# A change to a kernel

A Trainium2 kernel in raw Bass. Each change is traced through the code before it is run; then its result is given, and at the end why.

## The inputs

From the reference program:

~~~python
kernel_name = 'mk_gnn_preln_d1_gnn_r64_b75b6d'
_drawn_inputs = setup_inputs
def setup_inputs(seed: int=0):
    np.random.seed(seed)
    _w = jnp.asarray
    def _rec_inputs():
        import jax
        import jax.numpy as jnp
        _gk = jax.random.key(seed)
        x = -0.000202 + 1 * jax.random.normal(jax.random.fold_in(_gk, 1), (100000, 128), jnp.float32)
        src = jax.random.randint(jax.random.fold_in(_gk, 2), (50000,), 0, 100000, jnp.int32)
        dst = jax.random.randint(jax.random.fold_in(_gk, 3), (50000,), 0, 100000, jnp.int32)
        _o = jnp.argsort(dst, stable=True)
        src = src[_o]
        dst = dst[_o]
        edge_type_4 = jax.random.randint(jax.random.fold_in(_gk, 12), (50000,), 0, 4, jnp.int32)
        return (x, src, dst, edge_type_4)
    x, src, dst, edge_type_4 = _rec_inputs()
    def _L0_gnn_setup():
        import jax, jax.numpy as jnp
        import numpy as np
        N_NODES = 50000
        N_EDGES = 10000
        HIDDEN = 128
        EDGE_TYPES = 4
        key = jax.random.key(seed)
        ks = jax.random.split(key, 12)
        H, T = (HIDDEN, EDGE_TYPES)
        s1 = 1.0 / np.sqrt(2 * H)
        s2 = 1.0 / np.sqrt(H)
        return {'x': jax.random.normal(ks[0], (N_NODES, H), dtype=jnp.float32), 'edge_index': jax.random.randint(ks[1], (2, N_EDGES), 0, N_NODES, dtype=jnp.int64), 'edge_type': jax.random.randint(ks[2], (N_EDGES,), 0, T, dtype=jnp.int64), 'W1': jax.random.uniform(ks[3], (T, 2 * H, H), jnp.float32, -s1, s1), 'b1': jax.random.uniform(ks[4], (T, H), jnp.float32, -s1, s1), 'W2': jax.random.uniform(ks[5], (T, H, H), jnp.float32, -s2, s2), 'b2': jax.random.uniform(ks[6], (T, H), jnp.float32, -s2, s2), 'W_ih': jax.random.uniform(ks[7], (3 * H, H), jnp.float32, -s2, s2), 'W_hh': jax.random.uniform(ks[8], (3 * H, H), jnp.float32, -s2, s2), 'b_ih': jax.random.uniform(ks[9], (3 * H,), jnp.float32, -s2, s2), 'b_hh': jax.random.uniform(ks[10], (3 * H,), jnp.float32, -s2, s2)}
    _L0_gnn_all = _L0_gnn_setup()
    _L0_gnn_in = {k: v for k, v in _L0_gnn_all.items() if k in ('W1', 'b1', 'W2', 'b2', 'W_ih', 'W_hh', 'b_ih', 'b_hh')}
    del _L0_gnn_all
    return {'x': x, 'src': src, 'dst': dst, 'edge_type_4': edge_type_4, 'L0_gnn_W1': _L0_gnn_in['W1'], 'L0_gnn_b1': _L0_gnn_in['b1'], 'L0_gnn_W2': _L0_gnn_in['W2'], 'L0_gnn_b2': _L0_gnn_in['b2'], 'L0_gnn_W_ih': _L0_gnn_in['W_ih'], 'L0_gnn_W_hh': _L0_gnn_in['W_hh'], 'L0_gnn_b_ih': _L0_gnn_in['b_ih'], 'L0_gnn_b_hh': _L0_gnn_in['b_hh']}
def setup_inputs(seed=0):
    import zlib
    import numpy as np
    out = dict(_drawn_inputs(seed))
    spreads = {}
    factors = {'L0_gnn_b1': 27.024, 'L0_gnn_b2': 6.062, 'L0_gnn_b_hh': 4.909, 'L0_gnn_b_ih': 2.683}
    for name, (base, spread) in spreads.items():
        noise = np.random.default_rng([zlib.crc32(name.encode()), seed]).standard_normal(out[name].shape)
        drawn = base * np.exp(spread * noise) if base else spread * noise
        out[name] = jnp.asarray(drawn.astype(out[name].dtype))
    for name, factor in factors.items():
        out[name] = (out[name] * factor).astype(out[name].dtype)
    return out
~~~

## The kernel

This version passes the check below. Parts that the changes do not touch are left out, as marked.

~~~python
from contextlib import ExitStack
import concourse.bass as bass
from concourse import mybir
F32 = mybir.dt.float32
F32R = mybir.dt.float32r
I32 = mybir.dt.int32
ALU = mybir.AluOpType
ACT = mybir.ActivationFunctionType
AX_X = mybir.AxisListType.X
P = 128
D = 128
TYPES = 4
TILES = 4
GROUP = TILES * P
HALF = GROUP // 2
WIN = 64
EPS = 1e-5
RSQRT_SEED = 0x5F3759DF
CAP_TILES = 102
CAP = CAP_TILES * P
UNITS = 2 * CAP_TILES
PITCH = 272
ROW = 2 * D + 1
TAG = 2 * D
UNROLL = 8
HEAD = 64
LAG = 20
AHEAD = 7
MARGIN = 5
PIECES = (32, 16, 8)
LONGEST = PIECES[0]
VALUE_BITS = 17
KEY_ONE = 1 << 29
PICK_OPS = 22
SPAN = (1 << 12) - 1
WRITE_FROM = 16
WRITE_EVERY = 4
WRITE_HEAD = 112
LIST_HEAD = 128
LN_COLS = 32
LN_ROOTS = 12
def groups_of(rows):
    return -(-rows // GROUP)
def due(value):
    return not isinstance(value, int) or value > 0
def within(g, count):
    return not isinstance(g, int) or 0 <= g < count
def uses(g, slot, ring, inc):
    return (g - slot) * (inc // ring) + inc
def pipeline(nc, eng, last, loop_end, step, head=HEAD):
    for i in range(0, head):
        step(i, i % UNROLL)
    with nc.Fori(head, loop_end - UNROLL + 1, UNROLL, engines=[eng.engine], hint_back_edge=True) as i:
        for j in range(UNROLL):
            step(i + j, j)
    for i in range(loop_end, last + 1):
        step(i, i % UNROLL)
def gnn_layer(nc, x, edge_rows, dst_cols, dst_flat, types, W1, b1, W2, b2, WihT, WhhT, b_ih, b_hh, out):
    NODES = x.shape[0]
    NG = groups_of(NODES)
    EG = edge_rows.shape[1]
    ECOLS = EG * TILES
    EROWS = ECOLS * P
    SEGMENTS = -(-ECOLS // P)
    BOUNDS = 2 * NG
    BP = BOUNDS // 4
    LAST = NG - 1 + LAG + 2
    LOOP_END = (UNITS - 2) // UNROLL * UNROLL
    JUNK = TYPES * CAP
    WRITES = SEGMENTS * TYPES * 2 * len(PIECES)
    lists = nc.dram_tensor("lists", (JUNK + WRITES * P * LONGEST, 2), I32, kind="Internal").ap()
    DENSE = TYPES * CAP
    MROWS = DENSE + NG * GROUP
    messages = nc.dram_tensor("messages", (MROWS, PITCH), F32, kind="Internal").ap()
    node_sums = nc.dram_tensor("node_sums", (NG * GROUP + P, D), F32, kind="Internal").ap()
    starts_dram = nc.dram_tensor("starts", (P * 16,), I32, kind="Internal").ap()
    ctx = ExitStack()
    with ctx:
        def sb(name, shape, dt=F32):
            return ctx.enter_context(nc.sbuf_tensor(name, shape, dt))
        def sem(name):
            return ctx.enter_context(nc.semaphore(name))
# ... lines 83 to 112 left out
        picks = sb("picks", [P, (SEGMENTS - 1) * TYPES, 2, 2 * LONGEST], I32)
        rows_now = sb("rows_now", [P, UNROLL, 2, 2], I32)
        bound_i = sb("bound_i", [P, 4], I32)
        bound = sb("bound", [P, 4])
# ... lines 117 to 139 left out
        e_r = sb("e_r", [P, 2, 2 * P])
        e_msg = sb("e_msg", [P, UNROLL, 2, 260], F32R)
        bn = sb("bn", [P, 2, LN_COLS, 3])
        half_var = sb("half_var", [P, LN_COLS])
# ... lines 144 to 167 left out
        def borrow(buffer, at, width):
            return buffer.rearrange("p r w -> p (r w)")[:, at:at + width]
# ... lines 170 to 184 left out
        b2_two, b2_hi, b2_lo, b2_parts = (
            e_msg[:].rearrange("p r t w -> p (r t w)")[:, at * TYPES * D:(at + 1) * TYPES * D] for at in range(4))
        b2_two, b2_parts = b2_two.bitcast(F32), b2_parts.bitcast(F32)
        ends = n_d[:].rearrange("p r w -> p (r w)").bitcast(I32).rearrange("p (k e c) -> p k e c", k=SEGMENTS, e=2)
# ... lines 189 to 195 left out
        key_level = borrow(n_h[:], 7 * P, P).bitcast(I32)
        early = e_msg[:].rearrange("p r t w -> p (r t w)")[:, UNROLL // 2 * 520:].bitcast(F32)
        picks_0 = early[:, 0:4 * P].bitcast(I32).rearrange("p (t s w) -> p t s w", t=TYPES, s=2)
        real, kind_rows = early[:, 6 * P:7 * P], early[:, 7 * P:8 * P]
# ... lines 200 to 202 left out
        ROW_COLS = 2 * len(PIECES) * TYPES
# ... lines 204 to 239 left out
        bank = [ctx.enter_context(nc.psum_tensor(f"bank{b}", [P, GROUP], F32)) for b in range(8)]
# ... lines 241 to 305 left out
        e_gathered = [sem(f"e_gathered{s}") for s in range(UNROLL)]
        e_stored = [sem(f"e_stored{s}") for s in range(UNROLL)]
        ln_vared = sem("ln_vared")
        ln_seeded = sem("ln_seeded")
        ln_ops = sem("ln_ops")
        ln_rooted = sem("ln_rooted")
        ln_shifted = sem("ln_shifted")
        n_stats = sem("n_stats")
        e_tagged = sem("e_tagged")
        e_normed = sem("e_normed")
        e_turned = sem("e_turned")
# ... lines 317 to 348 left out
        N_WEIGHTS = 8
        N_SPLITS = 3
        NODE_TILES = NG * TILES
        LN_LAST = max(UNITS, NG - 1 + LAG - 8)
        LN_END = LN_LAST
        GENERAL_STEP = 16
        CHECK_STEP = 14
        block = ctx.enter_context(nc.Block())
        TAIL = NODES - (NG - 1) * GROUP
        parts = [(k, min(P, TAIL - k * P)) for k in range(TILES) if TAIL > k * P]
        def unit_rows(table, q, pair_):
            two = table[2 * pair_ * CAP:2 * (pair_ + 1) * CAP, :].rearrange("(t c) w -> c t w", t=2)
            return two[bass.ds((q - pair_) * (P // 2), P), :, :]
        def segment_of(q):
            return min(SEGMENTS - 1, -(-(q // 2 + 1 + MARGIN) // (P // TILES)) - 1)
        seg_rows = [min(P, ECOLS - k * P) for k in range(SEGMENTS)]
        @block.sync
        def _(sp):
            def load_segment(k):
                rows = slice(0, seg_rows[k])
                flat = slice(k * P * P, k * P * P + seg_rows[k] * P)
                sp.dma_start(type_rows[rows, k, :], types[0, flat].rearrange("(c p) -> c p", p=P)).then_inc(s_rows[k], 16)
                sp.dma_start(ends[rows, k, 1, :], dst_flat[flat].rearrange("(c p) -> c p", p=P)).then_inc(s_rows[k], 16)
# ... lines 372 to 383 left out
            sp.dma_start(bhh[:], b_hh).then_inc(s_weights, 16)
            sp.dma_start(b1_cols[:], b1.rearrange("t p -> p t"), allow_slow_non_contiguous=True).then_inc(s_weights, 16)
            sp.dma_start(b2_two[:], b2.rearrange("(a t) o -> a (t o)", a=1).to_broadcast([P, TYPES * D])
                         ).then_inc(s_weights, 16)
            def load_rows(q, m):
                s = m % UNROLL
                sp.dma_start(rows_now[:, s], unit_rows(lists, q, m % 2)).then_inc(l_loaded[s], 16)
            def wait_listed(k, pair_):
                sp.wait_ge(l_listed[k][pair_], 2 * len(PIECES) * 16)
            for q in range(2):
                wait_listed(0, q)
                load_rows(q, q)
            for n in range(2):
                sp.dma_start(pairs[:, n, :], dst_flat[n:n + EROWS].rearrange("(p c) -> p c", p=P)
                             ).then_inc(s_pairs, 16)
            def starts_and_general(i):
                if i == 7:
                    sp.wait_ge(s_starts_i, 1)
                    sp.dma_start(starts_dram.rearrange("(p c) -> p c", p=P), starts_i[:]).then_inc(s_starts_out, 16)
                    sp.wait_ge(s_starts_out, 16)
                    for n in range(2):
                        sp.dma_start(starts_two[:, n, :], starts_dram[4 * n:4 * n + 16 * BP]
                                     .rearrange("(p c) -> p c", p=BP)).then_inc(s_starts_two, 16)
                    sp.dma_start(starts[:], starts_dram[0:4 * BOUNDS].rearrange("(a n) -> a n", a=1)
                                 ).then_inc(s_starts, 16)
                if i == GENERAL_STEP:
                    sp.wait_ge(s_general, 1)
                    with sp.If(sp.value_load(general[:], min_val=0, max_val=1) > 0):
                        for k in range(SEGMENTS):
                            sp.dma_start(type_rows[0:seg_rows[k], k, :],
                                         types[0, k * P * P:k * P * P + seg_rows[k] * P].rearrange("(c p) -> c p", p=P)
                                         ).then_inc(g_typed, 16)
                        sp.wait_ge(g_blank, 1)
                        with sp.Fori(0, NODE_TILES) as n:
                            sp.dma_start(node_sums[bass.ds(n * P, P), :], g_zero).then_inc(g_cleared, 16)
                        sp.dma_start(node_sums[NG * GROUP:NG * GROUP + P, :], g_zero).then_inc(g_cleared, 16)
                        sp.wait_ge(g_scattered, 16 * ECOLS)
                        sp.dma_start(g_row_in, node_sums[0:P, :]).then_inc(g_loaded, 16)
                        with sp.Fori(0, NODE_TILES) as n:
                            sp.wait_ge(g_split, n + 1)
                            sp.dma_start(messages[bass.ds(n * P + DENSE, P), 0:ROW],
                                         g_row_out[:, 0:ROW]).then_inc(g_stored, 16)
                            sp.wait_ge(g_stored, 16 * n + 16)
                            sp.dma_start(g_row_in, node_sums[bass.ds(n * P + P, P), :]).then_inc(g_loaded, 16)
                        sp.wait_ge(g_starts, 1)
                    sp.wait_ge(s_starts, 16)
            def step(i, m):
                q, s = i + 2, (m + 2) % UNROLL
                if within(q, UNITS):
                    if isinstance(i, int):
                        if segment_of(q) > segment_of(q - 2):
                            wait_listed(segment_of(q), q % 2)
                        if due(q - 7):
                            sp.wait_ge(e_tagged, q - 7)
                    load_rows(q, m + 2)
                if isinstance(i, int) and i == LIST_HEAD - 1:
                    for k in range(segment_of(q) + 1, SEGMENTS):
                        for pair_ in range(2):
                            wait_listed(k, pair_)
                if isinstance(i, int):
                    starts_and_general(i)
                g, s = i - LAG + 2, (m - LAG + 2) % 4
                if within(g, NG):
                    firsts = nc.values_load_multi_w_load_instructions(
                        starts[0:1, bass.ds(8 * g, 8)], engines=[mybir.EngineType.SP],
                        min_val=0, max_val=MROWS - WIN, skip_runtime_bounds_check_because=
                        "check_inputs flags any start past its list's last window, and general_sums replaces them all")[1]
                    if isinstance(g, int):
                        for q in range(0 if g == 0 else min(g + AHEAD, UNITS), min(g + AHEAD + 1, UNITS)):
                            sp.wait_ge(e_stored[q % UNROLL], uses(q, q % UNROLL, UNROLL, 16))
                    else:
                        q, qs = g + AHEAD, (m - LAG + 2 + AHEAD) % UNROLL
                        sp.wait_ge(e_stored[qs], uses(q, qs, UNROLL, 16))
                    if isinstance(g, int) and due(g - 3):
                        sp.wait_ge(n_summed, g - 3)
                    for half in range(2):
                        for t in range(TYPES):
                            at = t % 2 * WIN
                            if half == 1 and t == 3 and within(g + LAG - 6, UNITS):
                                sp.wait_ge(e_tagged, g + LAG - 6)
                            sp.dma_start(n_win[at:at + WIN, s, 2 * half + t // 2, 0:ROW].bitcast(F32),
                                         messages[bass.ds(firsts[4 * half + t], WIN), 0:ROW]
                                         ).then_inc(n_windowed[s], 16)
            pipeline(nc, sp, LAST, LOOP_END, step, LIST_HEAD)
            for s in range(4):
                last = (NG - 1 - s) // 4 * 4 + s
                extra = 16 * (len(parts) - 1) if last == NG - 1 else 0
                sp.wait_ge(n_stored[s], uses(last, s, 4, 16) + extra)
        @block.gpsimd
        def _(pool):
            G = nc.gpsimd
            G.iota(iota_i[:], pattern=[[1, HALF]], base=0, channel_multiplier=0)
            G.iota(part_i[:], pattern=[[0, 1]], base=0, channel_multiplier=1)
            G.iota(spread_rows.rearrange("p (a n k) -> p a n k", a=3, k=2), pattern=[[0, 3], [1, TYPES * CAP // P // 3], [0, 2]],
                   base=0, channel_multiplier=0).then_inc(s_spread, 1)
            G.iota(spare_i[:, 0:SEGMENTS * ROW_COLS], pattern=[[P * LONGEST, SEGMENTS * ROW_COLS]], base=JUNK,
                   channel_multiplier=LONGEST)
            G.iota(list_base_i, pattern=[[CAP, TYPES]], base=0, channel_multiplier=0)
            G.iota(base_i[:], pattern=[[HALF, 2 * NG]], base=0, channel_multiplier=0)
            G.iota(bound_i[:], pattern=[[HALF, 4]], base=0, channel_multiplier=4 * HALF)
            G.iota(limit_i[:], pattern=[[0, 16]], base=(AHEAD + 1) // 2 * P, channel_multiplier=P)
            G.iota(bound_line_i, pattern=[[HALF, 4 * P]], base=0, channel_multiplier=0)
            G.memset(three_halves[:], 1.5)
            G.memset(g_power[:], -0.5).then_inc(s_iota, 1)
            def write_half(h):
                job, side = h // 2, h % 2
                k, t = job // TYPES, job % TYPES
                rows = slice(0, seg_rows[k])
                source = (picks_0[rows, t, side, :] if k == 0 else picks[rows, job - TYPES, side, :])
                for z, size in enumerate(PIECES):
                    at = 2 * (LONGEST - size) if side else 0
                    written = l_listed[k][t // 2] if side else l_left[job % 2]
                    G.indirect_dma_start(lists, bass.IndirectOffsetOnAxis(ap=list_rows[rows, k, z, side, t:t + 1], axis=0),
                                         source[:, at:at + 2 * size], None).then_inc(written, 16)
            def wait_half(h):
                job, side = h // 2, h % 2
                pool.wait_ge(s_pick, PICK_OPS * (job + 1))
                pool.wait_ge(s_rowed, 1 if job < TYPES else SEGMENTS)
                if side:
                    pool.wait_ge(l_left[job % 2], (job // 2 + 1) * len(PIECES) * 16)
            def gather(q, m, ends_):
                s = m % UNROLL
                for end in ends_:
                    for t in range(2):
                        G.indirect_dma_start(e_x[:, s, 2 * end + t, :], None, x,
                                             bass.IndirectOffsetOnAxis(ap=rows_now[:, s, t, end:end + 1], axis=0)
                                             ).then_inc(e_gathered[s], 16)
            def transfers_may_start(turn):
                pool.wait_ge(l_gated, turn)
                G.tensor_tensor(gate_word[:, 0:1], g_power[0:1, 0:1], g_power[0:1, 0:1], ALU.add).then_inc(l_gated, 1)
            def general_sums():
                pool.wait_ge(s_general, 1)
                with pool.If(pool.value_load(general[:], min_val=0, max_val=1) > 0):
                    pool.wait_ge(g_cleared, 16 * (NODE_TILES + 1))
                    G.tensor_tensor(gate_word[:, 1:2], g_power[0:1, 0:1], g_power[0:1, 0:1], ALU.add).then_inc(g_gated, 1)
                    with pool.Fori(0, ECOLS) as c:
                        pool.wait_ge(g_indexed, c + 1)
                        pool.wait_ge(g_gated, 3 * c + 1)
                        G.tensor_tensor(gate_word[:, 1:2], g_power[0:1, 0:1], g_power[0:1, 0:1], ALU.add).then_inc(g_gated, 1)
                        for end in range(2):
                            G.indirect_dma_start(g_x[:, end, :], None, x,
                                                 bass.IndirectOffsetOnAxis(ap=g_idx[:, end:end + 1], axis=0)
                                                 ).then_inc(g_xed, 16)
                        G.indirect_dma_start(g_sum, None, node_sums,
                                             bass.IndirectOffsetOnAxis(ap=g_idx[:, 2:3], axis=0)).then_inc(g_fetched, 16)
                        pool.wait_ge(g_vared, c + 1)
                        G.tensor_tensor(g_rstd[:], g_var[:], g_power[:], ALU.pow).then_inc(g_rooted, 1)
                        pool.wait_ge(g_summed, c + 1)
                        pool.wait_ge(g_gated, 3 * c + 2)
                        G.tensor_tensor(gate_word[:, 1:2], g_power[0:1, 0:1], g_power[0:1, 0:1], ALU.add).then_inc(g_gated, 1)
                        G.indirect_dma_start(node_sums, bass.IndirectOffsetOnAxis(ap=g_idx[:, 2:3], axis=0),
                                             g_sum, None).then_inc(g_scattered, 16)
                        pool.wait_ge(g_scattered, 16 * c + 16)
                        pool.wait_ge(g_gated, 3 * c + 3)
                        G.tensor_tensor(gate_word[:, 1:2], g_power[0:1, 0:1], g_power[0:1, 0:1], ALU.add).then_inc(g_gated, 1)
            pool.wait_ge(s_iota, 1)
            G.tensor_tensor(gate_word[:, 0:1], g_power[0:1, 0:1], g_power[0:1, 0:1], ALU.add).then_inc(l_gated, 1)
            pool.wait_ge(s_padded, 16)
            for h in range(2 * TYPES):
                wait_half(h)
                transfers_may_start(h + 1)
                write_half(h)
            def relative_tags(g, m):
                s = m % 4
                if not within(g, NG):
                    return
                if isinstance(g, int) and g == 0:
                    pool.wait_ge(s_bases, 1)
                pool.wait_ge(n_windowed[s], uses(g, s, 4, 128))
                if due(g - 1):
                    pool.wait_ge(n_seled, g - 1)
                G.tensor_tensor(n_rel[:, s % 2, :].rearrange("p (h k) -> p h k", h=2),
                                n_win[:, s, :, TAG].bitcast(F32).rearrange("p (h k) -> p h k", h=2),
                                base[:, bass.ds(2 * g, 2)].unsqueeze(2).to_broadcast([P, 2, 2]), ALU.add).then_inc(n_reled, 1)
            def inverse_roots(i, m):
                first = i - 5
                if m % 4 != 1 or not within(first, LN_END):
                    return
                slot = (m - 5) % UNROLL // 4
                made = [0]
                def linked(ins, count=1):
                    made[0] += count
                    ins.then_inc(ln_ops, count)
                    pool.wait_ge(ln_ops, first * (LN_ROOTS // 4) + made[0])
                pool.wait_ge(ln_seeded, first + 4)
                for old, new in ((root, root2), (root2, root), (root, None)):
                    linked(G.tensor_tensor(root_t[:], old[:], old[:], ALU.mult))
                    linked(G.tensor_tensor(root_u[:], root_t[:], half_var[:], ALU.mult))
                    linked(G.tensor_tensor(root_t[:], three_halves[:], root_u[:], ALU.subtract), 1 if new is not None else 2)
                    if new is not None:
                        linked(G.tensor_tensor(new[:], root_t[:], old[:], ALU.mult))
                if due(first - 4):
                    pool.wait_ge(e_normed, first - 4)
                if due(first - LAG + 5):
                    pool.wait_ge(n_normed, first - LAG + 5)
                G.tensor_tensor(rstd[:, slot, :], root_t[:], root[:], ALU.mult).then_inc(ln_rooted, 4)
            def half_of(i):
                if not isinstance(i, int) or i < WRITE_FROM or (i - WRITE_FROM) % WRITE_EVERY:
                    return None
                h = 2 * TYPES + (i - WRITE_FROM) // WRITE_EVERY
                return h if h < 2 * TYPES * SEGMENTS else None
            def step(i, m):
                h = half_of(i)
                if within(i, UNITS):
                    pool.wait_ge(l_loaded[m % UNROLL], uses(i, m % UNROLL, UNROLL, 16))
                    if due(i - 7):
                        pool.wait_ge(e_normed, i - 7)
                if h is not None:
                    wait_half(h)
                transfers_may_start(i + 1 + 2 * TYPES)
                if within(i, UNITS):
                    gather(i, m, (0,))
                relative_tags(i - LAG + 1, m - LAG + 1)
                if within(i, UNITS):
                    gather(i, m, (1,))
                if h is not None:
                    write_half(h)
                inverse_roots(i, m)
                if isinstance(i, int) and i == 3:
                    pool.wait_ge(s_rank_i, 1)
                    for b in range(4):
                        for k, table in enumerate((dst_flat[0:EROWS], types[0, :])):
                            G.indirect_dma_start(found[:, k, b, :], None, table.rearrange("(c p) -> c p", p=P),
                                                 bass.IndirectOffsetOnAxis(ap=rank_i[:, b:b + 1], axis=0)
                                                 ).then_inc(s_found, 16)
                if isinstance(i, int) and i == GENERAL_STEP:
                    general_sums()
            pipeline(nc, pool, LAST, LOOP_END, step, WRITE_HEAD)
        @block.vector
        def _(dve):
            V = nc.vector
            chain = [0]
            def link(ins):
                chain[0] += 1
                ins.then_inc(s_prep, 1)
                dve.wait_ge(s_prep, chain[0])
            def begin():
                V.memset(counted[:], 0.0)
                V.memset(first_f[:], 0.0)
                V.memset(last_f[:], 0.0)
                V.memset(turn_mask[:], 0)
                V.memset(odd[:], 0.0)
                V.memset(bn[:], 0.0)
                V.memset(ones128[:], 1.0)
                dve.wait_ge(s_iota, 1)
                link(V.tensor_copy(part[:], part_i[:]))
                link(V.tensor_copy(iota[:], iota_i[:]))
                V.tensor_scalar(above_r[:], iota[:, 0:P], part[:], None, ALU.is_gt)
                V.tensor_copy(ones_r[:], ones128[:])
                V.tensor_scalar(value_mask[:], part_i[:], 0.0, float((1 << VALUE_BITS) - 1), ALU.mult, ALU.add)
                V.tensor_scalar(level_mask[:], part_i[:], 0.0, float(SPAN << VALUE_BITS), ALU.mult, ALU.add)
                V.tensor_copy(spare_rows, spare_rows_i)
                V.tensor_copy(list_base, list_base_i)
                link(V.tensor_scalar(ident[:], iota[:, 0:P], part[:], None, ALU.is_equal))
                V.tensor_tensor(turn_mask[:, 1:2], value_mask[:], level_mask[:], ALU.bitwise_or)
            def count_segment(k):
                rows = slice(0, seg_rows[k])
                dve.wait_ge(s_rows[k], 32)
                link(V.tensor_scalar(real[rows, :], ends[rows, k, 1, :], float(NODES), None, ALU.is_lt))
                link(V.scalar_tensor_tensor(out=kind_rows[rows, :], in0=type_rows[rows, k, :], scalar=1.0,
                                            in1=real[rows, :], op0=ALU.add, op1=ALU.mult))
                for t in range(TYPES):
                    ins = V.tensor_scalar(masks[rows, k, t, :], kind_rows[rows, :], float(t + 1), None, ALU.is_equal)
                link(ins)
                V.memset(counted[rows, k, TYPES:], 1.0)
                link(V.tensor_reduce(counted[rows, k, 0:TYPES], masks[rows, k, :, :].bitcast(F32), AX_X, ALU.add))
                V.tensor_copy(counted_r[:, k, :], counted[:, k, :]).then_inc(s_counted, 1)
            def turn_sources():
                dve.wait_ge(s_edges, 16)
                V.tensor_copy(src_f.rearrange("p (g j) -> p g j", j=TILES), edge_cols[:, :, 0:TILES]).then_inc(s_src, 1)
# ... lines 654 to 694 left out
                def after(n):
                    dve.wait_ge(s_pick, PICK_OPS * job + n)
# ... lines 697 to 730 left out
            def keep_records():
                dve.wait_ge(s_dst, 16)
                V.tensor_copy(dst_f[:], dst_i[:])
                for k in range(2):
                    V.tensor_copy(records[:, :, k:k + 1].rearrange("p (g j) a -> p g (j a)", j=TILES),
                                  edge_cols[:, :, k * TILES:(k + 1) * TILES])
# ... lines 737 to 766 left out
            def rank_bounds():
                V.tensor_copy(bound[:], bound_i[:])
                link(V.tensor_copy(bound_line, bound_line_i))
                for k in range(SEGMENTS):
                    rows = slice(0, seg_rows[k])
                    ins = V.tensor_scalar(passed[rows, k, :], bound_line[rows, :], last_f[rows, k:k + 1], None, ALU.is_gt)
                ins.then_inc(s_passed, 1)
                dve.wait_ge(s_ranked, 1)
                link(V.tensor_copy(ranked[:], bank[3][:, 0:4 * (TYPES + 1)].rearrange("p (b t) -> p b t", b=4)))
                V.tensor_scalar(rank_i[:], ranked[:, :, TYPES], float(ECOLS - 1), None, ALU.min).then_inc(s_rank_i, 1)
            def list_totals():
                link(V.tensor_copy(listed[:], bank[3][:, 64:64 + SEGMENTS * TYPES].rearrange("p (k t) -> p k t", k=SEGMENTS)))
                for k in range(1, SEGMENTS):
                    link(V.tensor_tensor(listed[:, k, :], listed[:, k, :], listed[:, k - 1, :], ALU.add))
            def find_starts():
                dve.wait_ge(s_found, 16 * 8)
                link(V.tensor_copy(found_f, found))
                link(V.tensor_tensor(smaller, found_f[:, 0], bound[:].unsqueeze(2).to_broadcast([P, 4, P]), ALU.is_lt))
                for t in range(TYPES):
                    link(V.scalar_tensor_tensor(out=mine, in0=found_f[:, 1], scalar=float(t), in1=smaller,
                                                op0=ALU.is_equal, op1=ALU.mult))
                    link(V.tensor_reduce(count[:, :, t:t + 1].rearrange("p b a -> p (b a)"), mine, AX_X, ALU.add))
                    link(V.scalar_tensor_tensor(out=starts_f[:, :, t], in0=ranked[:, :, t], scalar=float(t * CAP),
                                                in1=count[:, :, t], op0=ALU.add, op1=ALU.add))
                V.tensor_copy(starts_i[:], starts_f[:].rearrange("p b t -> p (b t)")).then_inc(s_starts_i, 1)
# ... lines 792 to 830 left out
            def general_sums():
                dve.wait_ge(s_general, 1)
                with dve.If(dve.value_load(general[:], min_val=0, max_val=1) > 0):
# ... lines 834 to 885 left out
                    with dve.Fori(0, NODE_TILES) as n:
                        dve.wait_ge(g_loaded, 16 * n + 16)
                        V.tensor_copy(g_row_out[:, 0:D].bitcast(F32R), g_row_in)
                        V.tensor_copy(g_row_out[:, TAG:ROW], g_tag[:]).then_inc(g_blank, 1)
                        dve.wait_ge(g_blank, 2 * n + 3)
                        V.tensor_scalar(g_tag[:], g_tag[:], float(P), None, ALU.add).then_inc(g_blank, 1)
# ... lines 892 to 899 left out
            def tile_pair_stats(slot, col, rows):
                return V.bn_stats(bn[:, slot, col:col + 2, :].rearrange("p k c -> p (k c)"),
                                  rows.rearrange("p t d -> p d t"))
            def edge_stats(q, m):
                s, r = m % UNROLL, m % 4
                dve.wait_ge(e_gathered[s], uses(q, s, UNROLL, 64))
                for k in range(0, 4, 2):
                    last = tile_pair_stats(s // 4, 8 * r + k, e_x[:, s, k:k + 2, :])
                return last
            def node_stats(g, m, batch_m):
                s, r, slot = m % UNROLL, batch_m % 4, batch_m % UNROLL // 4
                tail = isinstance(g, int) and g == NG - 1
                dve.wait_ge(n_loaded[s], uses(g, s, UNROLL, 16) + (16 * (len(parts) - 1) if tail else 0))
                for k in range(0, TILES, 2):
                    last = tile_pair_stats(slot, 8 * r + 4 + k,
                                           n_x[:, s, k * D:(k + 2) * D].rearrange("p (t d) -> p t d", t=2))
                return last
            def ln_part(i, m, place):
                third = m % 4
                first = i - third - 4
                if third == 3 or not within(first, LN_END):
                    return
                slot = (m - third - 4) % UNROLL // 4
                if (third, place) == (0, 5):
                    dve.wait_ge(n_stats, min(i, LN_LAST) if isinstance(i, int) else i)
                    if due(first):
                        dve.wait_ge(ln_rooted, first)
                    V.tensor_scalar(half_var[:], bn[:, slot, :, 2], 0.5 / D, 0.5 * EPS, ALU.mult, ALU.add
                                    ).then_inc(ln_vared, 4)
                elif (third, place) == (0, 7):
                    dve.wait_ge(ln_vared, first + 4)
                    V.tensor_scalar(root[:].bitcast(I32), half_var[:].bitcast(I32), -0.5, float(RSQRT_SEED - (1 << 22)),
                                    ALU.mult, ALU.add).then_inc(ln_seeded, 4)
                elif (third, place) == (2, 3):
                    dve.wait_ge(ln_rooted, first + 4)
                    V.scalar_tensor_tensor(out=shift[:, slot, :], in0=bn[:, slot, :, 1], scalar=-1.0, in1=rstd[:, slot, :],
                                           op0=ALU.mult, op1=ALU.mult).then_inc(ln_shifted, 4)
            def step(i, m):
                g, s = i - LAG - 2, (m - LAG - 2) % 4
                if within(g, NG):
                    dve.wait_ge(n_back, g + 1)
                    if due(g - 3):
                        dve.wait_ge(n_stored[s], uses(g - 4, s, 4, 16))
                    V.tensor_tensor(n_out[:, s, :], n_xh[:, s, :], bank[BHN][:], ALU.subtract).then_inc(n_outed, 1)
                q, s = i - 10, (m - 10) % UNROLL
                if within(q, UNITS):
                    dve.wait_ge(e_high, q + 1)
                    V.tensor_tensor(e_msg[:, s, :, D:2 * D],
                                    bank[BE1][:, message_part].rearrange("p (t d) -> p t d", t=2),
                                    e_msg[:, s, :, 0:D].bitcast(F32), ALU.subtract).then_inc(e_low, 1)
                ln_part(i, m, 0)
                g, s = i - LAG + 1, (m - LAG + 1) % 4
                if within(g, NG):
                    dve.wait_ge(n_reled, g + 1)
                    if due(g - 1):
                        dve.wait_ge(n_summed, g - 1)
                    for k in range(4):
                        ins = V.tensor_scalar(n_sel[:, s % 2, k, :], iota[:], n_rel[:, s % 2, k:k + 1], None, ALU.is_equal)
                    ins.then_inc(n_seled, 1)
                ln_part(i, m, 1)
                last = None
                if within(i - 1, UNITS):
                    last = edge_stats(i - 1, m - 1)
                g, s = i - LAG, (m - LAG) % 2
                if within(g, NG):
                    dve.wait_ge(n_red, g + 1)
                    dve.wait_ge(n_gate_hn, g + 1)
                    if due(g - 1):
                        dve.wait_ge(n_ned, g - 1)
                    V.scalar_tensor_tensor(out=n_t[:, s, :], in0=bank[BHN][:], scalar=bhh[:, 2:3], in1=n_r[:, s, :],
                                           op0=ALU.add, op1=ALU.mult).then_inc(n_ted, 1)
                ln_part(i, m, 2)
                g, s = i - LAG + 1, (m - LAG + 1) % UNROLL
                if within(g, NG):
                    dve.wait_ge(n_normed, g + 1)
                    V.tensor_tensor(n_xh[:, s % 4, :], n_h[:, s % 2, :], n_x[:, s, :], ALU.add).then_inc(n_xhed, 1)
                ln_part(i, m, 3)
                if within(g, NG):
                    dve.wait_ge(n_hhi, g + 1)
                    V.tensor_tensor(n_h_lo[:, s % 2, :], bank[BT[s % 2]][:], n_h_hi[:, s % 2, :].bitcast(F32),
                                    ALU.subtract).then_inc(n_hlo, 1)
                ln_part(i, m, 4)
                if within(g, NG):
                    dve.wait_ge(n_ahi, g + 1)
                    V.tensor_tensor(n_a_lo[:, s % 2, :], bank[BA][:], n_a_hi[:, s % 2, :].bitcast(F32),
                                    ALU.subtract).then_inc(n_alo, 1)
                g, s = i - LAG, (m - LAG) % 2
                if within(g, NG):
                    dve.wait_ge(n_gate_in, g + 1)
                    dve.wait_ge(n_ted, g + 1)
                    V.tensor_tensor(n_t[:, s, :], bank[BIN][:], n_t[:, s, :], ALU.add).then_inc(n_ued, 1)
                if within(i - LAG + 8, NG):
                    last = node_stats(i - LAG + 8, m - LAG + 8, m - 1)
                if last is not None:
                    last.then_inc(n_stats, 1)
                q, s = i - 4, (m - 4) % UNROLL
                if within(q, UNITS):
                    if due(q - 7):
                        dve.wait_ge(e_stored[s], uses(q - 8, s, UNROLL, 16))
                    V.tensor_copy(e_msg[:, s, :, TAG].bitcast(F32), rows_now[:, s, :, 1]).then_inc(e_tagged, 1)
                ln_part(i, m, 5)
                g, s = i - LAG, (m - LAG) % 2
                if within(g, NG):
                    dve.wait_ge(n_ned, g + 1)
                    V.tensor_tensor(n_d[:, s, :], bank[BT[s]][:], n_n[:, s, :], ALU.subtract).then_inc(n_ded, 1)
                ln_part(i, m, 6)
                if within(g, NG):
                    dve.wait_ge(n_zed, g + 1)
                    dve.wait_ge(n_ded, g + 1)
                    if due(g - 1):
                        dve.wait_ge(n_back, g - 1)
                    V.tensor_tensor(n_e[:, s, :], n_d[:, s, :], n_zc[:, s, :], ALU.mult).then_inc(n_eed, 1)
                ln_part(i, m, 7)
                if isinstance(i, int) and i == 0:
                    keep_records()
                    for k in range(1, SEGMENTS):
                        count_segment(k)
                        key_segment(k)
                        row_segment(k)
                for job in jobs_of(i):
                    pick_job(job)
                if isinstance(i, int) and i == 1:
                    rank_bounds()
                if isinstance(i, int) and i == 5:
                    find_starts()
                if isinstance(i, int) and i == CHECK_STEP:
                    check_inputs()
                if isinstance(i, int) and i == GENERAL_STEP:
                    general_sums()
            def jobs_of(i):
                if not isinstance(i, int) or not 1 <= i < CHECK_STEP:
                    return range(0)
                total, steps = TYPES * (SEGMENTS - 1), CHECK_STEP - 1
                return range(TYPES + total * (i - 1) // steps, TYPES + total * i // steps)
            begin()
            turn_sources()
            count_segment(0)
            key_segment(0)
            row_segment(0)
            for job in range(TYPES):
                pick_job(job)
            prepare_weights()
            pipeline(nc, dve, LAST, LOOP_END, step)
        @block.scalar
        def _(act):
            A = nc.scalar
            act.wait_ge(s_weights, 16 * N_WEIGHTS)
            for full, high in ((whh, whh_hi), (wih, wih_hi), (b2_two, b2_hi)):
                A.activation(high[:], full[:], ACT.Copy).then_inc(s_split, 1)
            def wait_norm(i, m):
                third = (m - 7) % 4
                act.wait_ge(ln_shifted, i - 7 - third + 4)
                return (m - 7) % UNROLL // 4, 8 * third
            def normalise_edges(i, m, tiles):
                q, s = i - 7, (m - 7) % UNROLL
                if not within(q, UNITS):
                    return
                slot, col = wait_norm(i, m)
                if 0 in tiles and due(q - 1):
                    act.wait_ge(e_turned, q - 1)
                for k in tiles:
                    last = A.activation(e_h[:, s % 2, k, :], e_x[:, s, k, :], ACT.Relu,
                                        scale=rstd[:, slot, col + k:col + k + 1], bias=shift[:, slot, col + k:col + k + 1])
                if 3 in tiles:
                    last.then_inc(e_normed, 1)
            def normalise_nodes(i, m, tiles):
                g, s = i - LAG + 2, (m - LAG + 2) % UNROLL
                if not within(g, NG):
                    return
                slot, col = wait_norm(i, m)
                if 0 in tiles and isinstance(g, int) and g == 0:
                    act.wait_ge(s_pick, PICK_OPS * SEGMENTS * TYPES)
                if 0 in tiles and due(g - 1):
                    act.wait_ge(n_turned, g - 1)
                    act.wait_ge(n_xhed, g - 1)
# ... lines 1075 to 1081 left out
            def load_x(i, m):
                g, s = i - LAG + 9, (m - LAG + 9) % UNROLL
                if not within(g, NG):
                    return
                if due(g - 7):
                    act.wait_ge(n_xhed, g - 7)
                if isinstance(g, int) and g == NG - 1:
                    for k, rows in parts:
                        act.dma_start(n_x[0:rows, s, k * D:(k + 1) * D],
# ... lines 1091 to 1095 left out
            def store_messages(i, m):
                q, s = i - 10, (m - 10) % UNROLL
                if within(q, UNITS):
                    act.wait_ge(e_low, q + 1)
                    act.dma_start(unit_rows(messages, q, m % 2)[:, :, 0:ROW], e_msg[:, s, :, 0:ROW].bitcast(F32)
                                  ).then_inc(e_stored[s], 16)
            def store_out(i, m):
                g, s = i - LAG - 2, (m - LAG - 2) % 4
                if not within(g, NG):
                    return
                act.wait_ge(n_outed, g + 1)
                if isinstance(g, int) and g == NG - 1:
                    for k, rows in parts:
                        act.dma_start(out[g * GROUP + k * P:g * GROUP + k * P + rows, :],
                                      n_out[0:rows, s, k * D:(k + 1) * D]).then_inc(n_stored[s], 16)
                else:
                    act.dma_start(out[bass.ds(g * GROUP, GROUP), :].rearrange("(k p) d -> p k d", p=P),
                                  n_out[:, s, :].rearrange("p (k d) -> p k d", k=TILES)).then_inc(n_stored[s], 16)
            def step(i, m):
                normalise_edges(i, m, (0, 1, 2))
                g, s = i - LAG, (m - LAG) % 2
                if within(g, NG):
                    act.wait_ge(n_gate_r, g + 1)
# ... lines 1119 to 1123 left out
                q, s = i - 8, (m - 8) % 2
                if within(q, UNITS):
                    act.wait_ge(e_turned, q + 1)
                    if due(q - 1):
                        act.wait_ge(e_hid, q - 1)
                    A.activation(e_ht[:, s, :], bank[BE0][:], ACT.Copy).then_inc(e_evaced, 1)
                g, s = i - LAG + 1, (m - LAG + 1) % 2
                if within(g, NG):
                    act.wait_ge(n_turned, g + 1)
# ... lines 1133 to 1140 left out
                q, s = i - 9, (m - 9) % 2
                if within(q, UNITS):
                    act.wait_ge(e_hid, q + 1)
                    if due(q - 1):
# ... lines 1145 to 1150 left out
                normalise_nodes(i, m, (1, 2))
                g, s = i - LAG, (m - LAG) % 2
                if within(g, NG):
                    act.wait_ge(n_ued, g + 1)
# ... lines 1155 to 1163 left out
                q, s = i - 9, (m - 9) % UNROLL
                if within(q, UNITS):
                    act.wait_ge(e_messaged, q + 1)
                    act.wait_ge(e_tagged, q + 1)
                    A.activation(e_msg[:, s, :, 0:D], bank[BE1][:, message_part].rearrange("p (t d) -> p t d", t=2),
                                 ACT.Copy).then_inc(e_high, 1)
            pipeline(nc, act, LAST, LOOP_END, step)
        @block.tensor
        def _(pe):
            T = nc.tensor
# ... lines 1174 to 1178 left out
            def place_segment(k):
                pe.wait_ge(s_counted, k + 1)
                o = bank[2][0:seg_rows[k], k * TYPES:(k + 1) * TYPES]
                for earlier in range(k):
                    T.matmul(o, ones_r[:, 0:seg_rows[k]], counted_r[:, earlier, 0:TYPES], start=earlier == 0, stop=False)
                T.matmul(o, above_r[:, 0:seg_rows[k]], counted_r[:, k, 0:TYPES], start=k == 0, stop=True).then_inc(s_based, 1)
# ... lines 1185 to 1197 left out
            def product(o, w_hi, w_lo, v_hi, v_lo, start, stop):
                T.matmul(o, w_hi, v_hi, start=start, stop=False)
                T.matmul(o, w_hi, v_lo, start=False, stop=False)
                return T.matmul(o, w_lo, v_hi, start=False, stop=stop)
            def gate(b, row, s, sources):
                cols = slice(row * D, (row + 1) * D)
                for n, source in enumerate(sources):
                    w_hi, w_lo, v_hi, v_lo = {"h": (whh_hi, whh_lo, n_h_hi, n_h_lo),
                                              "a": (wih_hi, wih_lo, n_a_hi, n_a_lo)}[source]
                    last = product(bank[b][:], w_hi[:, cols], w_lo[:, cols], v_hi[:, s, :], v_lo[:, s, :],
                                   n == 0, n == len(sources) - 1)
                return last
# ... lines 1210 to 1238 left out
            def step(i, m):
                g, s = i - LAG, (m - LAG) % 2
                if within(g, NG):
                    pe.wait_ge(n_hlo, g + 1)
# ... lines 1243 to 1251 left out
                q, s = i - 8, (m - 8) % 2
                if within(q, UNITS):
                    pe.wait_ge(e_normed, q + 1)
                    if due(q):
# ... lines 1256 to 1258 left out
                    last.then_inc(e_turned, 1)
                g, s = i - LAG + 1, (m - LAG + 1) % 2
                if within(g, NG):
                    pe.wait_ge(n_normed, g + 1)
# ... lines 1263 to 1268 left out
                    if due(g):
                        pe.wait_ge(n_alo, g)
                    w = (m - LAG + 1) % 4
                    for half in range(2):
                        o = bank[BA][:, half * HALF:(half + 1) * HALF]
# ... lines 1274 to 1278 left out
                q, s = i - 9, (m - 9) % 2
                if within(q, UNITS):
                    pe.wait_ge(e_evaced, q + 1)
                    if due(q):
# ... lines 1283 to 1288 left out
                    last.then_inc(e_hid, 1)
                g, s = i - LAG, (m - LAG) % 2
                if within(g, NG):
                    if due(g):
# ... lines 1293 to 1296 left out
                q, s = i - 9, (m - 9) % 2
                if within(q, UNITS):
                    pe.wait_ge(e_relued, q + 1)
                    first = 2 * ((m - 9) % 2)
# ... lines 1301 to 1305 left out
                    last.then_inc(e_messaged, 1)
                g, s = i - LAG - 1, (m - LAG - 1) % 2
                if within(g, NG):
                    pe.wait_ge(n_eed, g + 1)
# ... lines 1310 to 1315 left out
                    last.then_inc(n_back, 1)
                if isinstance(i, int) and i == CHECK_STEP:
                    pe.wait_ge(s_odd, 1)
                    T.matmul(bank[BT[0]][0:1, 0:1], ones128[:, 0:1], odd_sum[:], start=True, stop=True
                             ).then_inc(s_odd_summed, 1)
                if isinstance(i, int) and i == GENERAL_STEP:
                    general_sums()
            pipeline(nc, pe, LAST, LOOP_END, step)
def kernel(**inputs):
# ... lines 1325 to 1351 left out
    args = [nc.dram_tensor(f"in_{name}", a.shape, mybir.dt.from_np(a.dtype), kind="ExternalInput").ap()
            for name, a in arrays.items()]
    out = nc.dram_tensor("out_0", arrays["x"].shape, F32, kind="ExternalOutput").ap()
# ... lines 1355 to 1358 left out
~~~

## The check

Each version is built for the chip and then run in the instruction-level simulator with its race detector on. The run must end, and the outputs must be finite and agree with the reference within bounds. A version can fail by a data race, a semaphore race, a deadlock, NaN or inf, wrong values, a read of memory that it has not written, or a refusal by the build. The simulator fills memory that was never written with NaN and refuses most reads of bytes that still belong to an earlier tile.

## Change 1, to the kernel above

~~~diff
--- before.py
+++ after.py
@@ -555,6 +555,14 @@
                 G.tensor_tensor(n_rel[:, s % 2, :].rearrange("p (h k) -> p h k", h=2),
                                 n_win[:, s, :, TAG].bitcast(F32).rearrange("p (h k) -> p h k", h=2),
                                 base[:, bass.ds(2 * g, 2)].unsqueeze(2).to_broadcast([P, 2, 2]), ALU.add).then_inc(n_reled, 1)
+            def wait_tags(q, m):
+                s = m % UNROLL
+                if within(q, UNITS) and due(q - 7):
+                    pool.wait_ge(e_stored[s], uses(q - 8, s, UNROLL, 16))
+            def write_tags(q, m):
+                s = m % UNROLL
+                if within(q, UNITS):
+                    G.tensor_copy(e_msg[:, s, :, TAG].bitcast(F32), rows_now[:, s, :, 1]).then_inc(e_tagged, 1)
             def inverse_roots(i, m):
                 first = i - 5
                 if m % 4 != 1 or not within(first, LN_END):
@@ -593,7 +601,9 @@
                 transfers_may_start(i + 1 + 2 * TYPES)
                 if within(i, UNITS):
                     gather(i, m, (0,))
+                wait_tags(i - 4, m - 4)
                 relative_tags(i - LAG + 1, m - LAG + 1)
+                write_tags(i - 4, m - 4)
                 if within(i, UNITS):
                     gather(i, m, (1,))
                 if h is not None:
@@ -992,11 +1002,6 @@
                     last = node_stats(i - LAG + 8, m - LAG + 8, m - 1)
                 if last is not None:
                     last.then_inc(n_stats, 1)
-                q, s = i - 4, (m - 4) % UNROLL
-                if within(q, UNITS):
-                    if due(q - 7):
-                        dve.wait_ge(e_stored[s], uses(q - 8, s, UNROLL, 16))
-                    V.tensor_copy(e_msg[:, s, :, TAG].bitcast(F32), rows_now[:, s, :, 1]).then_inc(e_tagged, 1)
                 ln_part(i, m, 5)
                 g, s = i - LAG, (m - LAG) % 2
                 if within(g, NG):
~~~

### Trace

1. Hunks.
 - Hunk 1 adds two Pool helpers. `wait_tags(q, m)` waits on `e_stored[s]`. `write_tags(q, m)` copies `rows_now[:, s, :, 1]` (int32) to `e_msg[:, s, :, TAG]` (fp32) and raises `e_tagged`.
 - Hunk 2 calls them in Pool's `step` for unit i-4, around `relative_tags` and between the two gathers.
 - Hunk 3 removes the same wait and copy from the Vector step.

2. Operand legality. Both tensors are in SBUF, [128, 2], with steps of 2 and 260 elements, and a Pool `tensor_copy` is an ordinary operation there. Row numbers lie far below 2^24, so the fp32 conversion is exact. No PSUM is touched, and each core works on its own partitions on both sides.

3. Values and indices.
 - Pool runs i = 0..111 unrolled, then 112..199 in the loop (88 trips' worth, divisible by 8), then 200..217, since NG = 196 and LAST = 217.
 - At i=4, q=0, s=0. At i=12, q=8, s=0, and the wait is (0-0)*2+16 = 16, the first store of slot 0.
 - In the loop j=0 gives s=(0-4)%8=4, and i=112 gives q=108, 108%8=4, so they agree. The wait is (100-4)*2+16 = 208, which is 13 stores, units 4,12,..,100.
 - The last tag is q=203 at i=207, making `e_tagged` 204. Nothing is skipped or doubled.

4. Do the tags see loaded rows? Pool ran `pool.wait_ge(l_loaded[m % UNROLL], ...)` for unit q at step q, four steps earlier. The reload of that slot waits for `e_tagged` at q+1. Read-after-write is closed.

5. Do the `e_msg` writers still respect the previous store? ACT writes columns 0:D after `act.wait_ge(e_tagged, q + 1)`, and Pool raised that after `e_stored` for q-8. The Vector engine writes D:2D after `e_high` q+1, which follows from ACT. The removed Vector wait is therefore carried transitively. The store itself waits for `e_low`, hence for the tag.

6. Startup aliases of `e_msg`. Slots 0-3 hold the `b2` pieces (columns 0..2047); slots 4-5 hold `picks_0`, `real` and `kind_rows`. The Vector queue formerly ordered the tag behind their use.
 - Pool's first tag is at i=4, after `pool.wait_ge(s_rank_i, 1)` at i=3. That increment is made in Vector step 1, after `prepare_weights()` and after step 0's `count_segment` calls.
 - For `picks_0`, the slot 4 tag comes at i=8. Pool has then waited for `l_loaded` of units 0 and 1, which sync issued after `wait_listed(0, 0)` and `(0, 1)`, each at 96. The left halves were waited through `l_left`.
 - The inside of `prepare_weights` and the aliases on lines 200 to 202 are left out. The printed lines show no conflict.

7. Does `e_tagged` still protect `rows_now` from the reload while gathers use its offsets? Sync's `load_rows(Q)` needs `e_tagged` >= Q-7. Formerly the Vector tag also implied `e_gathered` for that unit. Middle trip: Pool at step i waits in `relative_tags` for `n_seled` >= i-20. That increment belongs to Vector step i-2, so Vector step i-3 and its `edge_stats(i - 4)` are behind it. Unit i-4 is fully gathered before its tag, as `write_tags` comes after `relative_tags`.

8. The same before i=21.
 - From i=8, `e_normed` >= i-7 implies the batch's `ln_shifted`, raised in Vector step 4b+6 after `edge_stats(4b + 5)`, with b=(i-8)//4. At i=8 and 9 units through 5 are covered, which holds tags 4 and 5.
 - At i=10 and 11 `inverse_roots` of i=9 waited for Vector step 8, covering through 7. The pattern repeats every four.
 - At i=6 and 7 `inverse_roots` of i=5 covers through 3. At i=4 `s_rank_i` follows `edge_stats(0)`.

9. The remaining case is i=5, unit 1. No wait printed before that tag covers gather 1's completion, and sync's `load_rows(9)` comes before its own `s_starts_i` wait in step 7. Is the offset read still open? The Trainium skill's page on DMA says that SWDGE descriptors are computed by Q7 cores, and an indirect descriptor's address needs the offset. The offsets are then consumed by Pool's own instruction, and the tag at i=5 is issued three steps of Pool work later on that queue. The gate makes this firmer. `transfers_may_start` waits for the previous gate operation each step, and the gate of step 2 sits behind step 1's gathers. Its completion is awaited at step 3, but the GPSIMD page warns that queue order alone is no barrier between cores. A small risk remains if the checker treats offset reads as lasting until the transfer ends.

10. Other users of `e_tagged`. In the loop sync waits i-4 at step i, and step i+1 loads unit i+3, which needs i-4, exactly met. Window reuse in the loop rests on `e_stored` of unit i-11: its `e_low` is in Vector step i-1, after step i-2's wait on `n_ahi`, so it does not rest on the tag.

11. Could Pool's new wait form a cycle? At step i it needs the store of unit i-12, made in ACT step i-2. That store needs `e_low` from Vector step i-2 and `e_high` from ACT step i-3.
 - Vector through step i-3 needs `n_reled` from Pool step i-3 and gathers through unit i-4, all issued earlier.
 - ACT at i-2 needs `ln_shifted` from Vector step i-3 at the latest, with its roots from Pool step i-4.
 - Sync step i-1 needs `e_tagged` i-5, raised in Pool step i-2. Every arrow points backwards.
 - At i=16 the tags precede `general_sums`, so `s_general` gains no new dependence on them.

12. Semaphore use. Pool alone now raises `e_tagged`, once per unit in order. The next increment group of `e_stored[s]` requires the tag that follows the new wait, so different stores cannot meet that wait.

13. Weighing. Data, reuse of `e_msg`, counts and liveness close. The riskiest access is the reload of `rows_now` against gathers that the tag no longer directly follows. `relative_tags`' `n_seled` wait closes it in the steady state, and `e_normed` with `inverse_roots` early on. Only unit 1 rests on Pool consuming its offsets at descriptor generation. The forecast is a pass, with a data race as the leftover risk.

Verdict before the run: it passes the check (chance of passing: 69 in 100).

### Result

The version failed with a data race.

~~~text
RaceCondition: Single-core race (core 0)
WRITE(rows_now) without proper synchronization with prior op READ(rows_now) that updates e_gathered1 to 16, but this WRITE only waited on e_gathered1 >= 0. The current op is SDMA packets on HWDGE queue of SP (qSPDynamicHW) engines 0,1,2,3,4,5,6,7,8,9,10,11,12,13,14,15 (#30 on engine 0).
Prior Instruction I-8620 :  PL DMACopy out=[dt.float32@e_x_set+512:[[4096, 128], [1, 128]]] in=[dt.float32@in_x_set:[[128, 100000], [1, 128]], dt.int32@rows_now_set+4:[[32, 128], [1, 1]], R[Pool_last_index_8618]] queue=qPoolDynamic mode=Copy oob_is_err=True cce_op=AluOpType.bypass single_packet=False ant_dge_precooked=False  update:S[e_gathered1]+=16
Current Instruction I-87 :  SP DMACopy wait:S[e_tagged]>=2 out=[dt.int32@rows_now_set+4:[[32, 128], [2, 2], [1, 2]]] in=[dt.int32@lists_set+53248:[[2, 128], [26112, 2], [1, 2]]] queue=qSPDynamicHW mode=Copy oob_is_err=True cce_op=AluOpType.bypass single_packet=False ant_dge_precooked=True  update:S[l_loaded1]+=16
~~~

## Trying a fix

Step 9 names it: SP's reload of `rows_now` slot 1 waits only for `e_tagged` >= 2, while I-8620, a gather on `e_gathered1`, still counts as reading its offsets. `write_tags` must wait for all four gathers of its unit, as `edge_stats` formerly ensured.

~~~diff
--- before.py
+++ after.py
@@ -563,4 +563,5 @@
                 s = m % UNROLL
                 if within(q, UNITS):
+                    pool.wait_ge(e_gathered[s], uses(q, s, UNROLL, 64))
                     G.tensor_copy(e_msg[:, s, :, TAG].bitcast(F32), rows_now[:, s, :, 1]).then_inc(e_tagged, 1)
             def inverse_roots(i, m):
~~~

Unit 1 now needs `e_gathered[1]` >= 64, its four increments of 16, before `e_tagged` reaches 2; unit 9 needs 128. The transfers were issued four Pool steps earlier, so no cycle arises, and the slot's next gathers follow the wait on Pool's queue. SP's reload is therefore ordered for every unit. What remains is a hidden startup fault: a left-out alias of `e_msg` that Vector's queue formerly kept ahead of the tag. Chance of passing: 84 in 100.

The patched version passed the check.

The run confirms that the race is gone; the patched version was not run on a chip. The patch cures the fault by ordering the reload after the gathers' completion. "`write_tags` must wait" is too strong: an `e_gathered` wait before SP's reload would serve too. At step 5 Pool's queue, including unit 5's second pair of gathers, can now be held until unit 1's gathers land; at the other steps an earlier wait already covers the tagged unit's gathers.

## Why change 1 failed

The message supplies the deciding rule: the checker treats an indirect DMA's offset read as open until the DMA's completion has been waited for, directly or through another wait. Before the change, Vector's in-order queue put `edge_stats` of each unit ahead of that unit's tag.

Harm on a chip remains unclear. By the Trainium skill's GPSIMD page an instruction completes only when all eight cores are done.

The trace in hindsight. Step 9 went wrong. It found the exact hole ("No wait printed before that tag covers gather 1's completion") and then closed it with "The offsets are then consumed by Pool's own instruction". The gather's own semaphore, `e_gathered[s]`, was the completion to look for. Comparing the passing kernel's wait in `edge_stats` with Pool's waits up to step 5 was enough to find the missing order; that the checker demands it for an offset read is what the message adds.

Step 9 also leaned on a partition 0 gate, whose completion takes all eight cores; it too left the offset read open for the checker. Step 3's "88 trips' worth" is 88 values of i, that is 11 trips of 8. Steps 7 and 8 recount correctly for the other units. Step 13 repeated the gap and ranked it as leftover risk.

To carry over. When a semaphore's increment moves to another engine, list every completion the old engine had already waited for. For a reused offset buffer of an indirect DMA, require a wait that covers that DMA's completion in the first trips too.
